# Last two tiles' MLP tail split into single 128-column blocks that rotate over seven PSUM banks

A Trainium2 kernel in raw Bass, reviewed for correctness before it was run.

## The reference

~~~python
import numpy as np
import jax
import jax.numpy as jnp
def _softmax(x, axis=-1):
    return jax.nn.softmax(x, axis=axis)
def _gelu(x):
    return jax.nn.gelu(x, approximate=True)
def _silu(x):
    return jax.nn.silu(x)
def _sigmoid(x):
    return jax.nn.sigmoid(x)
def _layernorm(x, axis=-1, eps=1e-05):
    m = jnp.mean(x, axis=axis, keepdims=True)
    v = jnp.var(x, axis=axis, keepdims=True)
    return (x - m) / jnp.sqrt(v + eps)
def _scatter_add(tgt, idx, src, axis=0):
    return tgt.at[idx].add(src)
def _segment_sum(src, seg, n):
    return jax.ops.segment_sum(src, seg, n)
kernel_name = 'mk_dlrm_tower_d1_rec_r8_6635b7'
def setup_inputs(seed: int=0):
    np.random.seed(seed)
    _w = jnp.asarray
    def _rec_inputs():
        import jax
        import jax.numpy as jnp
        _tk = jax.random.key(seed)
        ids = jnp.stack([jax.random.randint(jax.random.fold_in(_tk, 200 + f), (2048,), 0, v, jnp.int32) for f, v in enumerate([125000, 1000, 12500, 12500, 12500, 1000, 12500, 1250, 1000, 12500, 1250, 1250, 1000, 1000, 1000, 1250, 12500, 12500, 12500, 1250, 1250, 1000, 1250, 1250, 1000, 1000])], axis=1)
        tbl_0 = 0.05 * jax.random.normal(jax.random.fold_in(_tk, 500 + 0), (125000, 128), jnp.float32)
        tbl_1 = 0.05 * jax.random.normal(jax.random.fold_in(_tk, 500 + 1), (1000, 128), jnp.float32)
        tbl_2 = 0.05 * jax.random.normal(jax.random.fold_in(_tk, 500 + 2), (12500, 128), jnp.float32)
        tbl_3 = 0.05 * jax.random.normal(jax.random.fold_in(_tk, 500 + 3), (12500, 128), jnp.float32)
        tbl_4 = 0.05 * jax.random.normal(jax.random.fold_in(_tk, 500 + 4), (12500, 128), jnp.float32)
        tbl_5 = 0.05 * jax.random.normal(jax.random.fold_in(_tk, 500 + 5), (1000, 128), jnp.float32)
        tbl_6 = 0.05 * jax.random.normal(jax.random.fold_in(_tk, 500 + 6), (12500, 128), jnp.float32)
        tbl_7 = 0.05 * jax.random.normal(jax.random.fold_in(_tk, 500 + 7), (1250, 128), jnp.float32)
        tbl_8 = 0.05 * jax.random.normal(jax.random.fold_in(_tk, 500 + 8), (1000, 128), jnp.float32)
        tbl_9 = 0.05 * jax.random.normal(jax.random.fold_in(_tk, 500 + 9), (12500, 128), jnp.float32)
        tbl_10 = 0.05 * jax.random.normal(jax.random.fold_in(_tk, 500 + 10), (1250, 128), jnp.float32)
        tbl_11 = 0.05 * jax.random.normal(jax.random.fold_in(_tk, 500 + 11), (1250, 128), jnp.float32)
        tbl_12 = 0.05 * jax.random.normal(jax.random.fold_in(_tk, 500 + 12), (1000, 128), jnp.float32)
        tbl_13 = 0.05 * jax.random.normal(jax.random.fold_in(_tk, 500 + 13), (1000, 128), jnp.float32)
        tbl_14 = 0.05 * jax.random.normal(jax.random.fold_in(_tk, 500 + 14), (1000, 128), jnp.float32)
        tbl_15 = 0.05 * jax.random.normal(jax.random.fold_in(_tk, 500 + 15), (1250, 128), jnp.float32)
        tbl_16 = 0.05 * jax.random.normal(jax.random.fold_in(_tk, 500 + 16), (12500, 128), jnp.float32)
        tbl_17 = 0.05 * jax.random.normal(jax.random.fold_in(_tk, 500 + 17), (12500, 128), jnp.float32)
        tbl_18 = 0.05 * jax.random.normal(jax.random.fold_in(_tk, 500 + 18), (12500, 128), jnp.float32)
        tbl_19 = 0.05 * jax.random.normal(jax.random.fold_in(_tk, 500 + 19), (1250, 128), jnp.float32)
        tbl_20 = 0.05 * jax.random.normal(jax.random.fold_in(_tk, 500 + 20), (1250, 128), jnp.float32)
        tbl_21 = 0.05 * jax.random.normal(jax.random.fold_in(_tk, 500 + 21), (1000, 128), jnp.float32)
        tbl_22 = 0.05 * jax.random.normal(jax.random.fold_in(_tk, 500 + 22), (1250, 128), jnp.float32)
        tbl_23 = 0.05 * jax.random.normal(jax.random.fold_in(_tk, 500 + 23), (1250, 128), jnp.float32)
        tbl_24 = 0.05 * jax.random.normal(jax.random.fold_in(_tk, 500 + 24), (1000, 128), jnp.float32)
        tbl_25 = 0.05 * jax.random.normal(jax.random.fold_in(_tk, 500 + 25), (1000, 128), jnp.float32)
        _rk = jax.random.fold_in(_tk, 7)
        r_dense_x = -0.000514642 + 1.00011 * jax.random.normal(jax.random.fold_in(_rk, 101), (2048, 128), jnp.float32)
        W_top1 = 0.0456912 * jax.random.normal(jax.random.fold_in(_tk, 801), (479, 512), jnp.float32)
        W_top2 = 0.0441942 * jax.random.normal(jax.random.fold_in(_tk, 802), (512, 256), jnp.float32)
        W_top3 = 0.0625 * jax.random.normal(jax.random.fold_in(_tk, 803), (256, 1), jnp.float32)
        b_top1 = jnp.zeros((512,), jnp.float32)
        b_top2 = jnp.zeros((256,), jnp.float32)
        return (r_dense_x, ids, tbl_0, tbl_1, tbl_2, tbl_3, tbl_4, tbl_5, tbl_6, tbl_7, tbl_8, tbl_9, tbl_10, tbl_11, tbl_12, tbl_13, tbl_14, tbl_15, tbl_16, tbl_17, tbl_18, tbl_19, tbl_20, tbl_21, tbl_22, tbl_23, tbl_24, tbl_25, W_top1, b_top1, W_top2, b_top2, W_top3)
    r_dense_x, ids, tbl_0, tbl_1, tbl_2, tbl_3, tbl_4, tbl_5, tbl_6, tbl_7, tbl_8, tbl_9, tbl_10, tbl_11, tbl_12, tbl_13, tbl_14, tbl_15, tbl_16, tbl_17, tbl_18, tbl_19, tbl_20, tbl_21, tbl_22, tbl_23, tbl_24, tbl_25, W_top1, b_top1, W_top2, b_top2, W_top3 = _rec_inputs()
    def _L0_rec_setup():
        import jax, jax.numpy as jnp
        import numpy as np
        F = 26
        D = 128
        B = 2048
        _TRIU_I, _TRIU_J = np.triu_indices(F + 1, k=1)
        _TRIU_I = jnp.asarray(_TRIU_I)
        _TRIU_J = jnp.asarray(_TRIU_J)
        key = jax.random.key(seed)
        k1, k2 = jax.random.split(key)
        sparse_x = jax.random.normal(k1, (B, F, D), dtype=jnp.float32)
        dense_x = jax.random.normal(k2, (B, D), dtype=jnp.float32)
        return {'sparse_x': sparse_x, 'dense_x': dense_x}
    _L0_rec_all = _L0_rec_setup()
    _L0_rec_in = {k: v for k, v in _L0_rec_all.items() if k in ()}
    del _L0_rec_all
    return {'r_dense_x': r_dense_x, 'ids': ids, 'tbl_0': tbl_0, 'tbl_1': tbl_1, 'tbl_2': tbl_2, 'tbl_3': tbl_3, 'tbl_4': tbl_4, 'tbl_5': tbl_5, 'tbl_6': tbl_6, 'tbl_7': tbl_7, 'tbl_8': tbl_8, 'tbl_9': tbl_9, 'tbl_10': tbl_10, 'tbl_11': tbl_11, 'tbl_12': tbl_12, 'tbl_13': tbl_13, 'tbl_14': tbl_14, 'tbl_15': tbl_15, 'tbl_16': tbl_16, 'tbl_17': tbl_17, 'tbl_18': tbl_18, 'tbl_19': tbl_19, 'tbl_20': tbl_20, 'tbl_21': tbl_21, 'tbl_22': tbl_22, 'tbl_23': tbl_23, 'tbl_24': tbl_24, 'tbl_25': tbl_25, 'W_top1': W_top1, 'b_top1': b_top1, 'W_top2': W_top2, 'b_top2': b_top2, 'W_top3': W_top3}
def reference(r_dense_x, ids, tbl_0, tbl_1, tbl_2, tbl_3, tbl_4, tbl_5, tbl_6, tbl_7, tbl_8, tbl_9, tbl_10, tbl_11, tbl_12, tbl_13, tbl_14, tbl_15, tbl_16, tbl_17, tbl_18, tbl_19, tbl_20, tbl_21, tbl_22, tbl_23, tbl_24, tbl_25, W_top1, b_top1, W_top2, b_top2, W_top3):
    import jax
    import jax.numpy as jnp
    def _L0_rec_ref(sparse_x, dense_x):
        import jax, jax.numpy as jnp
        import numpy as np
        F = 26
        D = 128
        B = 2048
        _TRIU_I, _TRIU_J = np.triu_indices(F + 1, k=1)
        _TRIU_I = jnp.asarray(_TRIU_I)
        _TRIU_J = jnp.asarray(_TRIU_J)
        combined = jnp.concatenate([sparse_x, dense_x[:, None, :]], axis=1)
        interact = jnp.einsum('bfd,bgd->bfg', combined, combined)
        return interact[:, _TRIU_I, _TRIU_J]
    e = jnp.stack([tbl_0[ids[:, 0]], tbl_1[ids[:, 1]], tbl_2[ids[:, 2]], tbl_3[ids[:, 3]], tbl_4[ids[:, 4]], tbl_5[ids[:, 5]], tbl_6[ids[:, 6]], tbl_7[ids[:, 7]], tbl_8[ids[:, 8]], tbl_9[ids[:, 9]], tbl_10[ids[:, 10]], tbl_11[ids[:, 11]], tbl_12[ids[:, 12]], tbl_13[ids[:, 13]], tbl_14[ids[:, 14]], tbl_15[ids[:, 15]], tbl_16[ids[:, 16]], tbl_17[ids[:, 17]], tbl_18[ids[:, 18]], tbl_19[ids[:, 19]], tbl_20[ids[:, 20]], tbl_21[ids[:, 21]], tbl_22[ids[:, 22]], tbl_23[ids[:, 23]], tbl_24[ids[:, 24]], tbl_25[ids[:, 25]]], axis=1)
    z = _L0_rec_ref(e, r_dense_x)
    z = z.reshape(z.shape[0], -1)
    h = jnp.concatenate([z, r_dense_x], axis=1)
    h = jnp.maximum(h @ W_top1 + b_top1, 0.0)
    h = jnp.maximum(h @ W_top2 + b_top2, 0.0)
    y = h @ W_top3
    return y
_drawn_inputs = setup_inputs
def setup_inputs(seed=0):
    import zlib
    import numpy as np
    out = dict(_drawn_inputs(seed))
    spreads = {'b_top1': (0.0, 0.1), 'b_top2': (0.0, 0.1)}
    factors = {}
    for name, (base, spread) in spreads.items():
        noise = np.random.default_rng([zlib.crc32(name.encode()), seed]).standard_normal(out[name].shape)
        drawn = base * np.exp(spread * noise) if base else spread * noise
        out[name] = jnp.asarray(drawn.astype(out[name].dtype))
    for name, factor in factors.items():
        out[name] = (out[name] * factor).astype(out[name].dtype)
    return out
~~~

## The kernel before

This version passed the check below.

~~~python
from contextlib import ExitStack
import numpy as np
import concourse.bass as bass
from concourse import mybir
P = 128
B = 2048
D = 128
NF = 27
DENSE = 26
QUAD = 32
SPG = P // QUAD
GROUPS = P // SPG
TILES = B // P
PAIRS = TILES // 2
S2 = 2 * P
ONEHOT = [1, 5, 8, 12, 13, 14]
EXTRA = [21, 24]
GATHERED = [f for f in range(26) if f not in ONEHOT + EXTRA] + EXTRA
COLUMN_OF = GATHERED + [DENSE] + ONEHOT
NG = len(GATHERED)
NO = len(ONEHOT)
NX = len(EXTRA)
NT = NO + NX
SPLIT = NO // 2 - 1
OH_ROWS = 1000
OH_K = 8
OH_P = OH_ROWS // OH_K
TCH = 4
TF = (NG + TCH - 1) // TCH
GC = 4
CG = GROUPS // GC
BK = 4
NPAIR = NF * (NF - 1) // 2
HALF = (NF - 1) // 2
TOP = NF - HALF
PITCH = NF + HALF
ZK = 3
ZP = NPAIR // ZK
H1, H2 = 512, 256
M1, M2 = H1 // P, H2 // P
F32 = mybir.dt.float32
F32R = mybir.dt.float32r
I32 = mybir.dt.int32
ALU = mybir.AluOpType
ACT = mybir.ActivationFunctionType
def pair_order():
    return [(g, (g + k) % NF) for g in range(NF) for k in range(1, HALF + 1)]
def top1_row_order():
    first = {}
    for i in range(NF):
        for j in range(i + 1, NF):
            first[(i, j)] = len(first)
    rows = []
    for a, b in pair_order():
        i, j = sorted((COLUMN_OF[a], COLUMN_OF[b]))
        rows.append(first[(i, j)])
    return rows + list(range(NPAIR, NPAIR + D))
def tile_steps(u, first, last):
    if u == 0:
        o = [[("O", 0, NO - 1)]]
        o += [[("O", 0, m)] for m in range(NO, NT)] if last else [[("O", 1, m)] for m in range(0, SPLIT)]
    else:
        o = [[("O", 1, m)] for m in range(SPLIT, NO - 1)]
    mlp = not (first and u == 0)
    z, l1, l2, l3 = ([("Z", 0)], [("L", 1)], [("L", 2)], [("L", 3)]) if mlp else ([], [], [], [])
    t = [[("T", c)] for c in range(TF)]
    g = [[("G", c)] for c in range(GC)]
    if last and u == 1:
        order = t[:-1] + [z, t[-1]] + g
    else:
        order = [t[0], t[1], o[0]] + t[2:-1] + [z, t[-1], o[1], l1, o[2], l2, g[0], g[1], l3, g[2], g[3]]
    return [step for part in order for step in part]
TAIL = [("L", TILES - 2, 1, 0), ("Z", TILES - 1, 0, 0), ("L", TILES - 2, 2, 1), ("L", TILES - 1, 1, 2),
        ("L", TILES - 2, 3, 3), ("L", TILES - 1, 2, 4), ("L", TILES - 1, 3, 6)]
def built_tables(u):
    return list(range(0, SPLIT + 1)) if u == 0 else list(range(SPLIT + 1, NO))
def build(nc, dense_t, ids, ids_t, w1, b1, w2, b2, w3, out, tables):
    with ExitStack() as ctx:
        def sb(name, shape, dt=F32):
            return ctx.enter_context(nc.sbuf_tensor(name, shape, dt))
        def psum(name, shape):
            return ctx.enter_context(nc.psum_tensor(name, shape, F32))
        def sem(name):
            return ctx.enter_context(nc.semaphore(name))
        ct = sb("ct", [P, 4, GROUPS, SPG, QUAD])
        gat = sb("gat", [P, 2, NG, D])
        idx = sb("idx", [P, 2, 26], I32)
        idb = sb("idb", [P, NT, S2], I32)
        tab_hi = sb("tab_hi", [P, NT, OH_K, D], F32R)
        tab_lo = sb("tab_lo", [P, NT, OH_K, D], F32R)
        ring = sb("ring", [P, 2, OH_K, S2], F32R)
        rowid_i = sb("rowid_i", [P, OH_K], I32)
        rowid = sb("rowid", [P, OH_K])
        ident = sb("ident", [P, P])
        raw_x = sb("raw_x", [P, OH_K * D])
        z1 = sb("z1", [P, GROUPS, NF])
        z2 = sb("z2", [P, NF, PITCH])
        zc = sb("zc", [P, NPAIR])
        zt = sb("zt", [P, ZK, P])
        dt = sb("dt", [P, 4, P])
        w1z = sb("w1z", [P, ZK, H1])
        w1d = sb("w1d", [P, H1])
        w2s = sb("w2s", [P, M1, H2])
        w3s = sb("w3s", [P, M2])
        b1s = sb("b1s", [P, M1])
        b2s = sb("b2s", [P, M2])
        h1 = sb("h1", [P, M1, P])
        h2 = sb("h2", [P, M2, P])
        yrow = sb("yrow", [1, 2, P])
        front = psum("front", [P, 2, TCH, P])
        prod = psum("prod", [P, 512])
        gram = psum("gram", [P, 2, CG, P])
        back = psum("back", [P, 512])
        tail_banks = [back[:, :]] + [front[:, i, :, :].rearrange("p f s -> p (f s)") for i in range(2)]
        ids_in = [sem(f"ids_in{i}") for i in range(2)]
        dense_in = [sem(f"dense_in{i}") for i in range(4)]
        gathered = [[sem(f"gathered{i}_{c}") for c in range(TF)] for i in range(2)]
        idb_in = [sem(f"idb_in{m}") for m in range(NT)]
        table_in = [sem(f"table_in{m}") for m in range(NT)]
        weights_in = sem("weights_in")
        rowid_made = sem("rowid_made")
        ident_zeroed = sem("ident_zeroed")
        ident_ready = sem("ident_ready")
        rowid_ready = sem("rowid_ready")
        pads_ready = sem("pads_ready")
        hi_ready = sem("hi_ready")
        lo_ready = sem("lo_ready")
        transposed = sem("transposed")
        front_free = sem("front_free")
        built = sem("built")
        used = sem("used")
        prod_free = sem("prod_free")
        gram_done = sem("gram_done")
        gram_act = sem("gram_act")
        gram_dve = sem("gram_dve")
        z1_turned = sem("z1_turned")
        z2_wrapped = sem("z2_wrapped")
        pairs_ready = sem("pairs_ready")
        back_done = sem("back_done")
        back_free = sem("back_free")
        tail_done = sem("tail_done")
        tail_free = sem("tail_free")
        y_out = sem("y_out")
        y_last = sem("y_last")
        def static(p, at_most):
            return isinstance(p, int) and p <= at_most
        def fill_columns(c, last=False):
            return range(c * TCH, min((c + 1) * TCH, NG - NX * last))
        def product_column(m):
            return NG + 1 + m if m < NO else NG - NX + m - NO
        def front_bank(par, u, c):
            return (TF * (2 * par + u) + c) % 2
        def ring_half(par, m):
            return (NO * par + m) % 2
        def raw_table(m):
            if m >= NO:
                return (z2[:, :, :].rearrange("p g f -> p (g f)") if m == NO else raw_x)[0:OH_P, 0:OH_K * D]
            flat = ct[:, 2:4, :, :, :].rearrange("p s g j f -> p (s g j f)")
            return flat[0:OH_P, m * OH_K * D:(m + 1) * OH_K * D]
        def run_pairs(eng, body):
            body(0, 0, False)
            with eng.Fori(0, (PAIRS - 2) // 2) as i:
                body(2 * i + 1, 1, False)
                body(2 * i + 2, 0, False)
            body(PAIRS - 1, (PAIRS - 1) % 2, True)
        block = ctx.enter_context(nc.Block())
        @block.sync
        def _(sp):
            def load_ids(t, u):
                sp.dma_start(idx[:, u, :], ids[bass.ds(t * P, P), :]).then_inc(ids_in[u], 16)
            def load_dense(t, slot):
                sp.dma_start(dt[:, slot, :], dense_t[:, bass.ds(t * P, P)]).then_inc(dense_in[slot], 16)
            def load_idb(p, m):
                src = ids_t[m:m + 1, bass.ds(p * S2, S2)].unsqueeze(0).to_broadcast([P, 1, S2])
                sp.dma_start(idb[:, m:m + 1, :], src).then_inc(idb_in[m], 16)
            load_ids(0, 0)
            for m in range(NT):
                load_idb(0 if m < NO else PAIRS - 1, m)
                sp.dma_start(raw_table(m), tables[(ONEHOT + EXTRA)[m]].rearrange("(p k) d -> p (k d)", k=OH_K)
                             ).then_inc(table_in[m], 16)
                if m == 0:
                    load_ids(1, 1)
                    load_dense(0, 0)
                    load_dense(1, 1)
            sp.dma_start(w1z[0:ZP, :, :], w1[0:NPAIR, :].rearrange("(k p) n -> p k n", p=ZP)).then_inc(weights_in, 16)
            sp.dma_start(w1d[:, :], w1[NPAIR:NPAIR + D, :]).then_inc(weights_in, 16)
            sp.dma_start(w2s[:, :, :], w2.rearrange("(k p) n -> p k n", p=P)).then_inc(weights_in, 16)
            with nc.allow_non_contiguous_dma(reason="small vectors, one element per partition"):
                sp.dma_start(w3s[:, :], w3.rearrange("(k p) n -> p (k n)", p=P)).then_inc(weights_in, 16)
                sp.dma_start(b1s[:, :], b1.rearrange("(k p) -> p k", p=P)).then_inc(weights_in, 16)
                sp.dma_start(b2s[:, :], b2.rearrange("(k p) -> p k", p=P)).then_inc(weights_in, 16)
            def pair(p, par, last):
                for u in range(2):
                    t = 2 * p + u
                    if not static(p, 0):
                        sp.wait_ge(transposed, TF * (t - 1))
                        load_ids(t, u)
                        load_dense(t, 2 * par + u)
                    for m in () if last else built_tables(u):
                        sp.wait_ge(built, OH_K * (NO * p + m + 1))
                        load_idb(p + 1, m)
            run_pairs(sp, pair)
        @block.gpsimd
        def _(pool):
            nc.gpsimd.iota(rowid_i[:, :], pattern=[[1, OH_K]], base=0, channel_multiplier=OH_K).then_inc(rowid_made, 1)
            nc.gpsimd.memset(ident[:, :], 0.0).then_inc(ident_zeroed, 1)
            pool.wait_ge(ident_zeroed, 1)
            nc.gpsimd.affine_select(out=ident[:, :], in_=ident[:, :], compare_op=ALU.not_equal, fill=1.0, base=0,
                                    pattern=[[-1, P]], channel_multiplier=1).then_inc(ident_ready, 1)
            def pair(p, par, last):
                for u in range(2):
                    t = 2 * p + u
                    pool.wait_ge(ids_in[u], 16 * (p + 1))
                    pool.nop(nofuse=True)
                    for c in range(TF):
                        if not static(p, 0):
                            pool.wait_ge(transposed, TF * (t - 2) + c + 1)
                            pool.nop(nofuse=True)
                        for i in fill_columns(c, last):
                            f = GATHERED[i]
                            nc.gpsimd.indirect_dma_start(
                                out=gat[:, u, i, :], out_offset=None, in_=tables[f][:, :],
                                in_offset=bass.IndirectOffsetOnAxis(ap=idx[:, u, f:f + 1], axis=0),
                            ).then_inc(gathered[u][c], 16)
            run_pairs(pool, pair)
        @block.tensor
        def _(pe):
            def transpose_fill(p, par, u, c, last):
                t = 2 * p + u
                cols = fill_columns(c, last)
                pe.wait_ge(gathered[u][c], 16 * len(fill_columns(c)) * p + 16 * len(cols))
                if not (static(p, 0) and TF * t + c < 2):
                    pe.wait_ge(front_free, TF * t + c - 1)
                for n, col in enumerate(cols):
                    ins = nc.tensor.transpose(front[:, front_bank(par, u, c), n, :], gat[:, u, col, :], ident[:, :])
                ins.then_inc(transposed, 1)
            def onehot_products(p, par, m):
                n = NO * p + m
                half = ring_half(par, m)
                if not (static(p, 0) and m == 0):
                    pe.wait_ge(prod_free, n)
                for k in range(OH_K):
                    pe.wait_ge(built, OH_K * n + k + 1)
                    nc.tensor.matmul(prod[:, 0:S2], tab_hi[0:OH_P, m, k, :], ring[0:OH_P, half, k, :],
                                     start=(k == 0), stop=False)
                    nc.tensor.matmul(prod[:, 0:S2], tab_lo[0:OH_P, m, k, :], ring[0:OH_P, half, k, :],
                                     start=False, stop=(k == OH_K - 1)).then_inc(used, 1)
            def gram_chunk(p, par, u, c, last):
                t = 2 * p + u
                n = GC * t + c
                if c == 0:
                    pe.wait_ge(front_free, TF * (t + 1))
                    if last:
                        pe.wait_ge(prod_free, NO * PAIRS + NX)
                if not (static(p, 0) and u == 0 and c < 2):
                    pe.wait_ge(gram_act, n - 1)
                    pe.wait_ge(gram_dve, n - 1)
                for i in range(CG):
                    four = ct[:, 2 * par + u, c * CG + i, :, :]
                    ins = nc.tensor.matmul(gram[:, c % 2, i, 0:SPG * NF].rearrange("p (j f) -> p j f", j=SPG),
                                           four.rearrange("p j f -> p (j f)"), four[:, :, 0:NF], start=True, stop=True)
                ins.then_inc(gram_done, 1)
            def transpose_pairs(bank):
                for k in range(ZK):
                    ins = nc.tensor.transpose(bank[0:ZP, k * P:(k + 1) * P], zc[:, k * ZP:(k + 1) * ZP], ident[:, :])
                return ins
            def layer(bank, n, slot):
                if n == 1:
                    for m in range(M1):
                        dst, units = bank[:, m * P:(m + 1) * P], slice(m * P, (m + 1) * P)
                        nc.tensor.matmul(dst, w1d[:, units], dt[:, slot, :], start=True, stop=False)
                        for k in range(ZK):
                            ins = nc.tensor.matmul(dst, w1z[0:ZP, k, units], zt[0:ZP, k, :],
                                                   start=False, stop=(k == ZK - 1))
                elif n == 2:
                    for m in range(M2):
                        for k in range(M1):
                            ins = nc.tensor.matmul(bank[:, m * P:(m + 1) * P], w2s[:, k, m * P:(m + 1) * P], h1[:, k, :],
                                                   start=(k == 0), stop=(k == M1 - 1))
                else:
                    for k in range(M2):
                        ins = nc.tensor.matmul(bank[0:1, 0:P], w3s[:, k:k + 1], h2[:, k, :],
                                               start=(k == 0), stop=(k == M2 - 1))
                return ins
            for m in range(NO - 1):
                pe.wait_ge(hi_ready, m + 1)
                pe.wait_ge(lo_ready, m + 1)
                onehot_products(0, 0, m)
            pe.wait_ge(hi_ready, NO)
            pe.wait_ge(lo_ready, NO)
            pe.wait_ge(ident_ready, 1)
            pe.wait_ge(pads_ready, 2)
            def pair(p, par, last):
                for u in range(2):
                    t = 2 * p + u
                    for kind, *q, n in tile_steps(u, static(p, 0), last):
                        if kind == "T":
                            transpose_fill(p, par, u, n, last)
                        elif kind == "O":
                            if n == NO:
                                pe.wait_ge(lo_ready, NT)
                            onehot_products(p + q[0], (par + q[0]) % 2, n)
                        elif kind == "G":
                            gram_chunk(p, par, u, n, last)
                        elif kind == "Z":
                            pe.wait_ge(pairs_ready, t)
                            if not static(t, 1):
                                pe.wait_ge(back_free, BK * (t - 1))
                            transpose_pairs(back).then_inc(back_done, 1)
                        else:
                            if static(t, 1):
                                pe.wait_ge(weights_in, 16 * 6)
                            pe.wait_ge(back_free, BK * (t - 1) + n)
                            layer(back, n, (2 * par + u - 1) % 4).then_inc(back_done, 1)
            run_pairs(pe, pair)
            for i, (kind, t, n, before) in enumerate(TAIL):
                if i == 0:
                    pe.wait_ge(back_free, BK * t + 1)
                if before:
                    pe.wait_ge(tail_free, before)
                if kind == "Z":
                    pe.wait_ge(pairs_ready, t + 1)
                    transpose_pairs(tail_banks[i % 3]).then_inc(tail_done, 1)
                else:
                    layer(tail_banks[i % 3], n, t % 4).then_inc(tail_done, 1)
        @block.scalar
        def _(act):
            def copy_products(p, par, m):
                act.wait_ge(used, OH_K * (NO * p + m + 1))
                src = prod[:, 0:S2].rearrange("p (s j g) -> p s j g", s=2, j=SPG)
                dst = ct[:, 2 * par:2 * par + 2, :, :, product_column(m)].rearrange("p s g j -> p s j g")
                nc.scalar.copy(dst, src).then_inc(prod_free, 1)
            def copy_fill(p, par, u, c, last):
                t = 2 * p + u
                slot = 2 * par + u
                if c == TF - 1:
                    act.wait_ge(dense_in[slot], (16 * (p // 2 + 1)) if isinstance(p, int) else 8 * (p + (2 - par)))
                    nc.scalar.copy(ct[:, slot, :, :, NG].rearrange("p g j -> p j g"),
                                   dt[:, slot, :].rearrange("p (j g) -> p j g", j=SPG))
                act.wait_ge(transposed, TF * t + c + 1)
                cols = fill_columns(c, last)
                src = front[:, front_bank(par, u, c), 0:len(cols), :].rearrange("p f (j g) -> p f j g", j=SPG)
                nc.scalar.copy(ct[:, slot, :, :, cols.start:cols.stop].rearrange("p g j f -> p f j g"), src
                               ).then_inc(front_free, 1)
            def copy_gram(p, u, c):
                t = 2 * p + u
                act.wait_ge(gram_done, GC * t + c + 1)
                if c == 0 and not (static(p, 0) and u == 0):
                    act.wait_ge(z1_turned, t)
                for j in (0, 1):
                    ins = nc.scalar.copy(z1[QUAD * j:QUAD * (j + 1), c * CG:(c + 1) * CG, :],
                                         gram[QUAD * j:QUAD * (j + 1), c % 2, :, NF * j:NF * (j + 1)])
                ins.then_inc(gram_act, 1)
            def copy_pairs(bank, free):
                nc.scalar.copy(zt[0:ZP, :, :].rearrange("p k s -> p (k s)"), bank[0:ZP, 0:ZK * P]).then_inc(free, 1)
            def finish_layer(bank, n, free):
                h, bias, blocks = ((h1, b1s, M1), (h2, b2s, M2))[n - 1]
                for m in range(blocks):
                    ins = nc.scalar.activation(h[:, m, :], bank[:, m * P:(m + 1) * P], ACT.Relu, bias=bias[:, m:m + 1])
                ins.then_inc(free, 1)
            def store_result(bank, t, row, free, count, stored):
                nc.scalar.copy(yrow[0:1, row, :], bank[0:1, 0:P]).then_inc(free, 1)
                act.wait_ge(free, count)
                act.dma_start(out[bass.ds(t * P, P), :].rearrange("s a -> a s"), yrow[0:1, row, :]).then_inc(stored, 16)
            def split_high(m):
                act.wait_ge(table_in[m], 16)
                nc.scalar.copy(tab_hi[0:OH_P, m, :, :].rearrange("p k d -> p (k d)"), raw_table(m)).then_inc(hi_ready, 1)
            for m in range(NO):
                split_high(m)
                if m == 2:
                    act.wait_ge(pads_ready, 1)
                if m >= 2:
                    copy_products(0, 0, m - 2)
            copy_products(0, 0, NO - 2)
            act.wait_ge(pads_ready, 2)
            act.wait_ge(weights_in, 16 * 6)
            def pair(p, par, last):
                for u in range(2):
                    t = 2 * p + u
                    for kind, *q, n in tile_steps(u, static(p, 0), last):
                        if static(p, 0) and (u, kind, n) == (0, "G", 0):
                            for m in range(NO, NT):
                                split_high(m)
                        if kind == "T":
                            copy_fill(p, par, u, n, last)
                        elif kind == "O":
                            copy_products(p + q[0], (par + q[0]) % 2, n)
                        elif kind == "G":
                            copy_gram(p, u, n)
                        elif kind == "Z":
                            act.wait_ge(back_done, BK * (t - 1) + 1)
                            copy_pairs(back, back_free)
                        else:
                            act.wait_ge(back_done, BK * (t - 1) + n + 1)
                            if n < 3:
                                finish_layer(back, n, back_free)
                            else:
                                if not static(t, 1):
                                    act.wait_ge(y_out, 16 * (t - 1))
                                store_result(back, t - 1, 0, back_free, BK * t, y_out)
            run_pairs(act, pair)
            act.wait_ge(y_out, 16 * (TILES - 2))
            for i, (kind, t, n, _) in enumerate(TAIL):
                act.wait_ge(tail_done, i + 1)
                if kind == "Z":
                    copy_pairs(tail_banks[i % 3], tail_free)
                elif n < 3:
                    finish_layer(tail_banks[i % 3], n, tail_free)
                elif t == TILES - 2:
                    store_result(tail_banks[i % 3], t, 0, tail_free, i + 1, y_out)
                else:
                    store_result(tail_banks[i % 3], t, 1, tail_free, i + 1, y_last)
            act.wait_ge(y_out, 16 * (TILES - 1))
            act.wait_ge(y_last, 16)
        @block.vector
        def _(dve):
            dve.wait_ge(rowid_made, 1)
            nc.vector.tensor_copy(rowid[:, :], rowid_i[:, :]).then_inc(rowid_ready, 1)
            nc.vector.memset(ct[:, 0:2, :, :, NF:QUAD], 0.0).then_inc(pads_ready, 1)
            dve.wait_ge(rowid_ready, 1)
            def build_onehots(p, par, m):
                n = NO * p + m
                dve.wait_ge(idb_in[m], 16 * (p + 1) if m < NO else 16)
                for k in range(OH_K):
                    if not (static(p, 0) and m < 2):
                        dve.wait_ge(used, OH_K * (n - 2) + k + 1)
                    nc.vector.tensor_scalar(ring[0:OH_P, ring_half(par, m), k, :], idb[0:OH_P, m, :],
                                            rowid[0:OH_P, k:k + 1], None, ALU.is_equal).then_inc(built, 1)
            def copy_gram(p, u, c):
                t = 2 * p + u
                dve.wait_ge(gram_done, GC * t + c + 1)
                if c == 0 and not (static(p, 0) and u == 0):
                    dve.wait_ge(z1_turned, t)
                for j in (2, 3):
                    ins = nc.vector.tensor_copy(z1[QUAD * j:QUAD * (j + 1), c * CG:(c + 1) * CG, :],
                                                gram[QUAD * j:QUAD * (j + 1), c % 2, :, NF * j:NF * (j + 1)])
                ins.then_inc(gram_dve, 1)
            def pick_pairs(t):
                dve.wait_ge(gram_act, GC * (t + 1))
                dve.wait_ge(gram_dve, GC * (t + 1))
                if not static(t, 0):
                    dve.wait_ge(pairs_ready, t)
                nc.vector.transpose(z2[:, :, 0:QUAD], z1[:, :, :].rearrange("p g f -> p f g")).then_inc(z1_turned, 1)
                dve.wait_ge(z1_turned, t + 1)
                nc.vector.tensor_copy(z2[:, TOP:NF, NF:PITCH], z2[:, TOP:NF, 0:HALF]).then_inc(z2_wrapped, 1)
                if not static(t, 0):
                    dve.wait_ge(back_done, BK * (t - 1) + 1)
                nc.vector.tensor_copy(zc[:, 0:TOP * HALF].rearrange("p (g k) -> p g k", k=HALF), windows(z2, 0, TOP))
                dve.wait_ge(z2_wrapped, t + 1)
                nc.vector.tensor_copy(zc[:, TOP * HALF:NPAIR].rearrange("p (g k) -> p g k", k=HALF),
                                      windows(z2, TOP, HALF)).then_inc(pairs_ready, 1)
            def split_low(m):
                dve.wait_ge(hi_ready, m + 1)
                nc.vector.tensor_sub(tab_lo[0:OH_P, m, :, :].rearrange("p k d -> p (k d)"), raw_table(m),
                                     tab_hi[0:OH_P, m, :, :].rearrange("p k d -> p (k d)")).then_inc(lo_ready, 1)
            for m in range(NO):
                split_low(m)
                build_onehots(0, 0, m)
            dve.wait_ge(lo_ready, NO)
            nc.vector.memset(ct[:, 2:4, :, :, NF:QUAD], 0.0).then_inc(pads_ready, 1)
            def pair(p, par, last):
                for u in range(2):
                    if not (static(p, 0) and u == 0):
                        pick_pairs(2 * p + u - 1)
                    for m in () if last else built_tables(u):
                        build_onehots(p + 1, 1 - par, m)
                    for m in range(NO, NT) if last and u == 0 else ():
                        build_onehots(p, par, m)
                    if static(p, 0) and u == 0:
                        for m in range(NO, NT):
                            split_low(m)
                        dve.wait_ge(lo_ready, NT)
                    for c in range(GC):
                        copy_gram(p, u, c)
            run_pairs(dve, pair)
            pick_pairs(TILES - 1)
def windows(z2, row, n):
    flat = z2[:, :, :].rearrange("p g f -> p (g f)")
    start = row * PITCH + row + 1
    rows = flat[:, start:start + (n - 1) * (PITCH + 1) + HALF]
    return bass.AP(tensor=rows.tensor, offset=rows.offset, ap=[list(rows.ap[0]), [PITCH + 1, n], [1, HALF]])
def kernel(**inputs):
    import concourse.bacc as bacc
    from concourse.bass_utils import run_bass_kernel_spmd as run
    nc = bacc.Bacc("TRN2", target_bir_lowering=False, num_devices=1)
    laid = {
        "dense_t": np.asarray(inputs["r_dense_x"]).T,
        "ids": inputs["ids"],
        "ids_t": np.ascontiguousarray(np.asarray(inputs["ids"]).T[ONEHOT + EXTRA]),
        "w1": np.asarray(inputs["W_top1"])[top1_row_order()],
        "b1": inputs["b_top1"],
        "w2": inputs["W_top2"],
        "b2": inputs["b_top2"],
        "w3": inputs["W_top3"],
    }
    for f in range(26):
        laid[f"tbl_{f}"] = inputs[f"tbl_{f}"]
    arrays, aps = {}, {}
    for name, a in laid.items():
        a = np.ascontiguousarray(a)
        arrays["in_" + name] = a
        aps[name] = nc.dram_tensor("in_" + name, a.shape, mybir.dt.from_np(a.dtype), kind="ExternalInput").ap()
    out = nc.dram_tensor("out_y", (B, 1), F32, kind="ExternalOutput").ap()
    tables = [aps.pop(f"tbl_{f}") for f in range(26)]
    build(nc, out=out, tables=tables, **aps)
    r = run(nc, [arrays], core_ids=[0])
    return r.results[0]["out_y"]
~~~

## The change

After the main loop, the MLP of the last two tiles has little other work to hide behind. The tail therefore hands over one 128-column block at a time instead of a whole layer, so ScalarE can apply bias and ReLU to one block while TensorE computes the next. The blocks rotate over seven PSUM banks: `back`, the two banks of `front`, and the four banks of `gram`, which is idle by then. Each `TAIL` entry names its block and the `tail_free` count its operands need, and a second term, `i - 6`, protects bank reuse.

~~~diff
--- before.py
+++ after.py
@@ -69,10 +69,12 @@
         order = t[:-1] + [z, t[-1]] + g
     else:
         order = [t[0], t[1], o[0]] + t[2:-1] + [z, t[-1], o[1], l1, o[2], l2, g[0], g[1], l3, g[2], g[3]]
     return [step for part in order for step in part]
-TAIL = [("L", TILES - 2, 1, 0), ("Z", TILES - 1, 0, 0), ("L", TILES - 2, 2, 1), ("L", TILES - 1, 1, 2),
-        ("L", TILES - 2, 3, 3), ("L", TILES - 1, 2, 4), ("L", TILES - 1, 3, 6)]
+X, Y = TILES - 2, TILES - 1
+TAIL = ([("L", X, 1, m, 0) for m in range(4)] + [("Z", Y, 0, 0, 0)] + [("L", X, 2, m, 4) for m in range(2)]
+        + [("L", Y, 1, m, 5) for m in range(4)] + [("L", X, 3, 0, 7)] + [("L", Y, 2, m, 11) for m in range(2)]
+        + [("L", Y, 3, 0, 14)])
 def built_tables(u):
     return list(range(0, SPLIT + 1)) if u == 0 else list(range(SPLIT + 1, NO))
 def build(nc, dense_t, ids, ids_t, w1, b1, w2, b2, w3, out, tables):
     with ExitStack() as ctx:
@@ -110,9 +112,10 @@
         front = psum("front", [P, 2, TCH, P])
         prod = psum("prod", [P, 512])
         gram = psum("gram", [P, 2, CG, P])
         back = psum("back", [P, 512])
-        tail_banks = [back[:, :]] + [front[:, i, :, :].rearrange("p f s -> p (f s)") for i in range(2)]
+        tail_banks = [back[:, 0:512]] + [front[:, i, :, :].rearrange("p f s -> p (f s)") for i in range(2)]
+        tail_banks += [gram[:, i, 4 * k:4 * k + 4, :].rearrange("p g s -> p (g s)") for i in range(2) for k in range(2)]
         ids_in = [sem(f"ids_in{i}") for i in range(2)]
         dense_in = [sem(f"dense_in{i}") for i in range(4)]
         gathered = [[sem(f"gathered{i}_{c}") for c in range(TF)] for i in range(2)]
         idb_in = [sem(f"idb_in{m}") for m in range(NT)]
@@ -263,25 +266,24 @@
             def transpose_pairs(bank):
                 for k in range(ZK):
                     ins = nc.tensor.transpose(bank[0:ZP, k * P:(k + 1) * P], zc[:, k * ZP:(k + 1) * ZP], ident[:, :])
                 return ins
-            def layer(bank, n, slot):
+            def layer_block(dst, n, m, slot):
+                units = slice(m * P, (m + 1) * P)
                 if n == 1:
-                    for m in range(M1):
-                        dst, units = bank[:, m * P:(m + 1) * P], slice(m * P, (m + 1) * P)
-                        nc.tensor.matmul(dst, w1d[:, units], dt[:, slot, :], start=True, stop=False)
-                        for k in range(ZK):
-                            ins = nc.tensor.matmul(dst, w1z[0:ZP, k, units], zt[0:ZP, k, :],
-                                                   start=False, stop=(k == ZK - 1))
+                    nc.tensor.matmul(dst, w1d[:, units], dt[:, slot, :], start=True, stop=False)
+                    for k in range(ZK):
+                        ins = nc.tensor.matmul(dst, w1z[0:ZP, k, units], zt[0:ZP, k, :], start=False, stop=(k == ZK - 1))
                 elif n == 2:
-                    for m in range(M2):
-                        for k in range(M1):
-                            ins = nc.tensor.matmul(bank[:, m * P:(m + 1) * P], w2s[:, k, m * P:(m + 1) * P], h1[:, k, :],
-                                                   start=(k == 0), stop=(k == M1 - 1))
+                    for k in range(M1):
+                        ins = nc.tensor.matmul(dst, w2s[:, k, units], h1[:, k, :], start=(k == 0), stop=(k == M1 - 1))
                 else:
                     for k in range(M2):
-                        ins = nc.tensor.matmul(bank[0:1, 0:P], w3s[:, k:k + 1], h2[:, k, :],
-                                               start=(k == 0), stop=(k == M2 - 1))
+                        ins = nc.tensor.matmul(dst[0:1, :], w3s[:, k:k + 1], h2[:, k, :], start=(k == 0), stop=(k == M2 - 1))
+                return ins
+            def layer(n, slot):
+                for m in range((M1, M2, 1)[n - 1]):
+                    ins = layer_block(back[:, m * P:(m + 1) * P], n, m, slot)
                 return ins
             for m in range(NO - 1):
                 pe.wait_ge(hi_ready, m + 1)
                 pe.wait_ge(lo_ready, m + 1)
@@ -310,20 +312,23 @@
                         else:
                             if static(t, 1):
                                 pe.wait_ge(weights_in, 16 * 6)
                             pe.wait_ge(back_free, BK * (t - 1) + n)
-                            layer(back, n, (2 * par + u - 1) % 4).then_inc(back_done, 1)
+                            layer(n, (2 * par + u - 1) % 4).then_inc(back_done, 1)
             run_pairs(pe, pair)
-            for i, (kind, t, n, before) in enumerate(TAIL):
+            for i, (kind, t, n, m, before) in enumerate(TAIL):
                 if i == 0:
                     pe.wait_ge(back_free, BK * t + 1)
-                if before:
-                    pe.wait_ge(tail_free, before)
+                if i == 3:
+                    pe.wait_ge(gram_act, GC * TILES)
+                    pe.wait_ge(gram_dve, GC * TILES)
+                if max(before, i - 6) > 0:
+                    pe.wait_ge(tail_free, max(before, i - 6))
                 if kind == "Z":
                     pe.wait_ge(pairs_ready, t + 1)
-                    transpose_pairs(tail_banks[i % 3]).then_inc(tail_done, 1)
+                    transpose_pairs(tail_banks[i % 7]).then_inc(tail_done, 1)
                 else:
-                    layer(tail_banks[i % 3], n, t % 4).then_inc(tail_done, 1)
+                    layer_block(tail_banks[i % 7][:, 0:P], n, m, t % 4).then_inc(tail_done, 1)
         @block.scalar
         def _(act):
             def copy_products(p, par, m):
                 act.wait_ge(used, OH_K * (NO * p + m + 1))
@@ -352,13 +357,11 @@
                                          gram[QUAD * j:QUAD * (j + 1), c % 2, :, NF * j:NF * (j + 1)])
                 ins.then_inc(gram_act, 1)
             def copy_pairs(bank, free):
                 nc.scalar.copy(zt[0:ZP, :, :].rearrange("p k s -> p (k s)"), bank[0:ZP, 0:ZK * P]).then_inc(free, 1)
-            def finish_layer(bank, n, free):
-                h, bias, blocks = ((h1, b1s, M1), (h2, b2s, M2))[n - 1]
-                for m in range(blocks):
-                    ins = nc.scalar.activation(h[:, m, :], bank[:, m * P:(m + 1) * P], ACT.Relu, bias=bias[:, m:m + 1])
-                ins.then_inc(free, 1)
+            def finish_block(src, n, m):
+                h, bias = ((h1, b1s), (h2, b2s))[n - 1]
+                return nc.scalar.activation(h[:, m, :], src, ACT.Relu, bias=bias[:, m:m + 1])
             def store_result(bank, t, row, free, count, stored):
                 nc.scalar.copy(yrow[0:1, row, :], bank[0:1, 0:P]).then_inc(free, 1)
                 act.wait_ge(free, count)
                 act.dma_start(out[bass.ds(t * P, P), :].rearrange("s a -> a s"), yrow[0:1, row, :]).then_inc(stored, 16)
@@ -392,25 +395,27 @@
                             copy_pairs(back, back_free)
                         else:
                             act.wait_ge(back_done, BK * (t - 1) + n + 1)
                             if n < 3:
-                                finish_layer(back, n, back_free)
+                                for m in range((M1, M2)[n - 1]):
+                                    ins = finish_block(back[:, m * P:(m + 1) * P], n, m)
+                                ins.then_inc(back_free, 1)
                             else:
                                 if not static(t, 1):
                                     act.wait_ge(y_out, 16 * (t - 1))
                                 store_result(back, t - 1, 0, back_free, BK * t, y_out)
             run_pairs(act, pair)
             act.wait_ge(y_out, 16 * (TILES - 2))
-            for i, (kind, t, n, _) in enumerate(TAIL):
+            for i, (kind, t, n, m, _) in enumerate(TAIL):
                 act.wait_ge(tail_done, i + 1)
                 if kind == "Z":
-                    copy_pairs(tail_banks[i % 3], tail_free)
+                    copy_pairs(tail_banks[i % 7], tail_free)
                 elif n < 3:
-                    finish_layer(tail_banks[i % 3], n, tail_free)
+                    finish_block(tail_banks[i % 7][:, 0:P], n, m).then_inc(tail_free, 1)
                 elif t == TILES - 2:
-                    store_result(tail_banks[i % 3], t, 0, tail_free, i + 1, y_out)
+                    store_result(tail_banks[i % 7], t, 0, tail_free, i + 1, y_out)
                 else:
-                    store_result(tail_banks[i % 3], t, 1, tail_free, i + 1, y_last)
+                    store_result(tail_banks[i % 7], t, 1, tail_free, i + 1, y_last)
             act.wait_ge(y_out, 16 * (TILES - 1))
             act.wait_ge(y_last, 16)
         @block.vector
         def _(dve):
~~~

## The check

The check is the build for the chip, then a run in the instruction-level simulator with its race detector on. The run must end, and the outputs must be finite and agree with the reference within bounds. The ways it can end:

A. it passes
B. a data race: two accesses to the same memory (SBUF, PSUM or DRAM) that nothing orders, a PSUM bank conflict among them
C. a semaphore race: a wait that different increments can meet, or an increment or clear that is not ordered with a wait and can change what the wait sees
D. deadlock or hang: instructions wait on each other for ever, whether the build finds the cycle, the simulator stops, or the run times out
E. NaN or inf turns up in an output or on the way
F. wrong values: finite, but they differ from the reference by more than the check allows
G. a read of memory that was never written or still holds another tile's data, or an access out of bounds
H. the build refuses the kernel: no space, an operand or instruction that the hardware rules do not allow, or a check of the builder such as low-precision accumulation
I. the chip stops the program with an error

## The review, before the run

**Tail schedule.** Entries are 0–3 X layer 1, 4 Z of Y, 5–6 X layer 2, 7–10 Y layer 1, 11 X layer 3, 12–13 Y layer 2, 14 Y layer 3 (X=14, Y=15). ScalarE adds exactly one to `tail_free` per entry, in order, so `tail_free >= k` means entries 0 to k-1 are drained. PE adds one to `tail_done` per entry on its last matmul.

**Bank reuse.** Entry i takes bank i % 7, whose last user is i-7, so it needs `tail_free >= i-6`. `max(before, i - 6)` gives 4,4,5,5,5,5,7,11,11,14 for i = 5 to 14. The bank needs for i = 7 to 14 are only 1 to 8, so they are covered.

**First use of each bank.**
- Entry 0 in `back`: `pe.wait_ge(back_free, BK * t + 1)` is 57. Tile 15 has only a Z step, so 57 is the final count and means tile 14's `zt` is copied.
- Entries 1–2 in `front`: tile 15's `gram_chunk` already waited for `front_free` 5*16, which is every fill copy.
- Entries 3–6 in `gram`: this is the new hazard, since both ScalarE and VectorE read `gram`. At i = 3 PE waits for `gram_act` and `gram_dve` at `GC * TILES` = 64, the final count of each. Later entries follow in PE order.

**PSUM layout.** The tensors take 4, 2, 8 and 2 KiB in order, so each `gram[:, i, 4*k:4*k+4, :]` is 4*128*4 = 2 KiB and exactly one bank. `prod` is not in the rotation. VectorE's remaining `pick_pairs(15)` touches SBUF only. Each bank holds one accumulation group at a time, so the whole-bank clear of `has_written` that the Trainium skill's PSUM page describes cannot damage an open group.

**SBUF operands.**
- `zt`: layer 1 of X reads it in entries 0–3. ScalarE overwrites it at entry 4 after `tail_done >= 5`. Y's layer 1 waits for `tail_free` 5.
- `h1`: X layer 2 waits for 4, so all four blocks are ready. Y's first write, at entry 7, waits for `tail_done >= 8`, after the reads in 5–6. Y layer 2 waits for 11, so blocks 7–10 are ready.
- `h2`: X layer 3 waits for 7. Y's overwrite at entry 12 waits for `tail_done >= 13`, after entry 11. Y layer 3 waits for 14.
- The first tail writes to `h1` and `h2` follow ScalarE's earlier waits for `back_done` 55 and 56, so tile 13's reads are over.
- `dt`: `t % 4` gives slots 2 and 3, matching the last pair with `par` = 1.
- `zc` for tile 15: written after `back_done` 57 and read after `pairs_ready` 16.

**Output.** Tile 14 uses `yrow` row 0 after `y_out` 224, the 14 earlier stores. `store_result` waits for `tail_free` `i + 1`, which is 12 and 15, its own increment. The final waits of 240 and 16 match the DMAs.

**Deadlock.** PE's wait at i = 3 needs gram copies that precede ScalarE's tail in program order. VectorE's copies need only `z1_turned` and main-loop counts. Entry 4 needs `pick_pairs(15)`, which does not depend on the tail. No cycle results.

**Main loop.** `layer` calls `layer_block` on the same `back` columns in the same matmul order, with one `back_done`. ScalarE still increments `back_free` only on the last block. `dst[0:1, :]` re-slices an AP, as the code already does elsewhere. Operand shapes and accumulation order are unchanged.

**Uninitialised reads.** Hidden-layer drains read `[:, 0:P]`, fully written. Z reads `0:ZP` by 384 columns, written by three transposes. Layer 3 reads one row.

**Least trusted place.** The hand-over of `gram` at i = 3 deserves the least trust, because two engines must both have let go. Both waits are present with final counts.

Chances: A 93%, B 3%, C 1%, D 1%, E 0.3%, F 0.7%, G 0.5%, H 0.4%, I 0.1%.

Forecast: A

## The result

The version passed the check.

## Why

The run ended with correct outputs and no race report. No earlier try and no run with a part left out is printed, so the slips below are worked out from the code and are not run.

**The hand-over of `gram`.** The tail now writes banks that ScalarE and VectorE drain. `gram_chunk` waits for `n - 1`, so the last chunk of tile 15 (n = 63) only proves 62 drains on each engine. Chunks 62 and 63 may still be being read. Entry 3 writes the first bank of `gram` half 0, where chunk 62 lies. What orders them is `if i == 3:` with `pe.wait_ge(gram_act, GC * TILES)` and `pe.wait_ge(gram_dve, GC * TILES)`, both 64, the final counts. Without the VectorE wait, entry 3 could overwrite partitions 64–127 while VectorE copies them. Placing the pair at `i == 4` would leave entry 3 unguarded against both engines. Entry 4 also waits for `pairs_ready` 16, and `pick_pairs` waits for both counts at 64, so entries 4–6 have a second guard. Entry 3 has only this one.

**Operands handed over in blocks.** ScalarE adds one to `tail_free` per entry, so `before` is a count of drained entries.
- X layer 2 reads all four blocks of `h1`, made by entries 0–3, and waits for 4. A 3 would leave block 3 unordered.
- Y layer 1 reads the `zt` that entry 4 refills, and waits for 5. A 4 would let it race with that copy.
- X layer 3 waits for 7, Y layer 2 for 11 and Y layer 3 for 14, each one past the last block it reads.

**Operands overwritten.** Each ScalarE write follows `act.wait_ge(tail_done, i + 1)`, and matmuls complete in program order. Entry 4 overwrites `zt` after entries 0–3 read it. Entries 7–10 overwrite `h1` after entries 5–6. Entries 12–13 overwrite `h2` after entry 11.

**Seven banks.** Entry i reuses the bank of entry i-7 and needs a count of i-6. For i = 7 to 14 that is 1 to 8, while `before` is 5, 5, 5, 5, 7, 11, 11, 14. The term `i - 6` in `max(before, i - 6)` is correct but never binds here. The data waits alone protect the banks.

**First use of the old banks.** `pe.wait_ge(back_free, BK * t + 1)` is 57 for t = 14. The loop gives 15 Z steps and 14*3 layer steps, which is 57. The `front` banks are covered by `pe.wait_ge(front_free, TF * (t + 1))`, which is 80 at tile 15.

**Values.** `layer_block` keeps the order of the matmuls and their `start`/`stop` flags. In `back`, each column block's group closes before the next opens. In the tail, each layer block has a bank to itself. The slot is `t % 4`, that is 2 and 3, as `2 * par + u` gave in the last pair.

**Not settled.** One pass does not show that each wait is needed, nor that the finer hand-over saves time. No timing is shown.

## On a chip

The simulator pass leaves open whether the tail is faster on a chip, since nothing shown times it. If an ordering of one bank were missing, the Trainium skill's PSUM page says two engines on the same bank and quadrant at the same time raise an error and can corrupt data; the waits in the code order every such pair traced here, but no chip run is shown.

## The review in hindsight

The forecast was right. The step that decided it was singling out the four `gram` banks as "the new hazard, since both ScalarE and VectorE read `gram`" and checking that the waits at `i == 3` use the final count of 64 for both engines. Comparing `before` with `i - 6` by numbers closed the bank reuse, and listing reader and overwriter for `zt`, `h1` and `h2` closed the operand hand-overs.

Two points could be sharper. "Each bank holds one accumulation group at a time" is loose. The Z entry puts three transposes into one bank, and in the main loop `back` holds several groups one after another. Neither harms anything, because each group's last instruction is issued before the next group's first, so no open group loses its bits.

The review also lets entries 4–6 rest on PE order after entry 3. It does not say that `pairs_ready` guards them too, so that entry 3 alone depends on the new pair of waits.

## What to carry to other kernels

When a tail reuses a buffer that the main loop rotated, compare the loop's last wait with the final count: a wait for `n - 1` can leave the last chunks undrained, and the reads of every engine that drains the buffer must be ordered before the first new write. When a hand-over is cut into smaller blocks, renumber every threshold and check three needs for each entry: operands ready, operands no longer read before they are overwritten, and the bank free. Work out which term of a combined wait binds, because the other is then untested.
